# A change to a kernel

A Trainium2 kernel in raw Bass for eight cores. Each change is traced through the code before it is run; then its result is given, and at the end why.

## The inputs

From the reference program:

~~~python
kernel_name = 'mk_adaln_d1_jaxref_2048_7e5292'
~~~

The reference program's inputs, by name, type and shape, before any split over the cores:

~~~text
L0_attn_x: float32 [8, 2048, 2048]
L0_attn_Wq: float32 [2048, 2048]
L0_attn_Wk: float32 [2048, 512]
L0_attn_Wv: float32 [2048, 512]
L0_attn_Wo: float32 [2048, 2048]
L0_ffn_gate_w: float32 [2048, 6144]
L0_ffn_up_w: float32 [2048, 6144]
L0_ffn_down_w: float32 [6144, 2048]
L0_ffn_gate_scale: float32 [6144]
L0_ffn_up_scale: float32 [6144]
L0_ffn_down_scale: float32 [2048]
L0_c: float32 [8, 2048]
L0_wmod: float32 [2048, 12288]
~~~

## The kernel

This version passes the check below. Parts that the changes do not touch are left out, as marked.

~~~python
import math
from contextlib import ExitStack
import numpy as np
import concourse.bass as bass
import concourse.mybir as mybir
from concourse.bass_utils import run_bass_kernel_spmd
F32 = mybir.dt.float32
BF16 = mybir.dt.bfloat16
F8 = mybir.dt.float8e4
AF = mybir.ActivationFunctionType
ALU = mybir.AluOpType
AX = mybir.AxisListType
D = 2048
T = 2048
NK = 16
H, HK, HD = 16, 4, 128
I = 6144
NM = 48
EPS = 1e-5
QSCALE = 1.0 / math.sqrt(HD)
BIG = 1e30
SA, CA, GA_, SB, CB, GB_ = range(6)
_CACHE = {}
MODS = [(v, s) for s in range(4) for v in (SB, CB)]
MOD_STEP = [0, 1, 2, 3, 4, 5, 7, 8]
WB_SEQ = [["wv"] + [("m",) + MODS[i] for i in range(6)] + ["wq2"]
          + [("m", GA_, s) for s in range(4)],
          ["wk", "wq1"] + [("m",) + MODS[i] for i in (6, 7)] + ["wq3"]]
def attention_plan():
    plan = [[] for _ in range(262)]
    def put(tiles, first, slots):
        n = 16 * len(tiles)
        for i in range(n):
            sl = plan[first + i * slots // n]
            tile, kc = tiles[i // 16], i % 16
            if sl and sl[-1][0] == tile:
                sl[-1][2] = kc + 1
            else:
                sl.append([tile, kc, kc + 1])
    for j in range(15):
        tiles = [("q", j + 1, r) for r in range(4)]
        if j in MOD_STEP:
            tiles.append(("m",) + MODS[MOD_STEP.index(j)])
        if j == 12:
            tiles.insert(2, ("m", GA_, 0))
        if j == 13:
            tiles.insert(1, ("m", GA_, 1))
        if j == 14:
            tiles.insert(0, ("m", GA_, 2))
        put(tiles, 16 * j, 16)
    put([("m", GA_, 3)] + [("wo", t) for t in range(4)], 240, 20)
    return plan
PLAN = attention_plan()
HEAD = ([("k", tt, kh) for tt in range(2) for kh in range(4)]
        + [("v", tc) for tc in range(8, 16)]
        + [("k", tt, kh) for tt in range(2, 4) for kh in range(4)])
SA_BEHIND = {("k", 0, 3): 0, ("k", 1, 1): 1, ("k", 1, 3): 2, ("v", 9): 3,
             ("v", 11): 4, ("v", 14): 5, ("k", 2, 1): 6, ("k", 3, 1): 7}
def dense_order():
    order = [("m", CA, s) for s in range(4)]
    order += [("v", tc) for tc in range(8)]
    for tile in HEAD:
        order.append(tile)
        if tile in SA_BEHIND:
            order.append(("sa", SA_BEHIND[tile]))
    order += [("b", 0), ("b", 1)]
    order += [("q", 0, r) for r in range(4)]
    for sl in PLAN:
        order += [tile for tile, lo, hi in sl if hi == 16]
    order += [("wo", t) for t in range(4, 64)]
    return order
ORDER = dense_order()
IDX = {key: i for i, key in enumerate(ORDER)}
# ... lines 74 to 77 left out
FF_ACC = {52 + 10 * s + i: (s, i) for s in range(4) for i in range(4)}
FF_MOD = {56: 0, 66: 1, 76: 2, 86: 3}
DN_LAG = [6 * tc // 8 for tc in range(8)]
NSL = 262
def pos(b):
    return (b + 2) % 4
def key_blocks(qc):
    return min(qc + 1, 5)
def build():
    nc = bass.Bass("TRN2", target_bir_lowering=False)
    stack = ExitStack()
    def dram(name, shape, dtype, kind):
        return nc.dram_tensor(name, shape, dtype, kind=kind).ap()
    xin = dram("x", [T, D], F32, "ExternalInput")
    wq = dram("wq", [D, H * HD], F32, "ExternalInput")
# ... lines 93 to 107 left out
    BASE, LIMIT = 16640, 229344
    def sb(name, shape, dtype, off):
        size = int(np.prod(shape[1:])) * mybir.dt.size(dtype)
        assert off % 32 == 0 and off + size <= LIMIT, (name, off, size)
        return nc.alloc_sbuf_tensor_at(name, shape, dtype, offset=off)
    O_S = BASE
    id_bf = sb("id_bf", [128, 128], BF16, O_S)
# ... lines 115 to 117 left out
    csil = sb("csil", [128, 16], F32, O_S + 1600)
    gsus = sb("gsus", [128, 96], F32, O_S + 1664)
    modc = sb("modc", [128, 4, 16], F32, O_S + 2048)
    bn = sb("bn", [128, 2, 24], F32, O_S + 2304)
    mv = sb("mv", [128, 32, 2], F32, O_S + 2496)
    vare = sb("vare", [128, 32], F32, O_S + 2752)
    sd = sb("sd", [128, 32], F32, O_S + 2880)
    rstd = sb("rstd", [128, 32], F32, O_S + 3008)
    negmax = sb("negmax", [128, 2], F32, O_S + 3136)
    esum = sb("esum", [128, 2], F32, O_S + 3168)
    rsum = sb("rsum", [128, 2], F32, O_S + 3200)
    junk = sb("junk", [128, 2, 128], F32, O_S + 3232)
    bias = sb("bias", [128, 2, 4], F32, O_S + 4256)
    O_C = O_S + 4608
    csib = sb("csib", [128, 16, 128], BF16, O_C)
    wot = sb("wot", [128, 2, 512], F32, O_C)
    gacc = sb("gacc", [128, 512], F32, O_C)
    ones = sb("ones", [128, 128], F32, O_C + 2048)
    O_H = O_C + 4096
# ... lines 137 to 139 left out
    O_A = O_H + 65536
    at = sb("at", [128, 4, 16, 512], BF16, O_A)
    O_K = O_A + 65536
    k_fm = [sb("k_fm%d" % g, [128, T], BF16, off) for g, off in
            enumerate((O_A + 45056, O_A + 61440, O_K + 4096, O_K + 12288))]
# ... lines 145 to 152 left out
    O_B = O_K + 16384
    wb = sb("wb", [128, 2, 16, 512], BF16, O_B)
# ... lines 155 to 157 left out
    O_Q = O_B + 32768
    q_fm = sb("q_fm", [128, 2, 4, 512], BF16, O_Q)
    s_p = sb("s_p", [128, 3, 640], BF16, O_Q + 8192)
    s_pt = sb("s_pt", [128, 2, 5, 4, 128], BF16, O_Q + 12032)
    h2st = sb("h2st", [128, 3, 512], BF16, O_Q + 16384)
    sy = sb("sy", [128, 2, 512], BF16, O_Q + 19456)
    h2b = [sb("h2b0", [128, 16, 512], BF16, O_B),
           sb("h2b1", [128, 16, 512], BF16, O_Q)]
    wa = [sb("wa%d" % i, [128, 16, 512], BF16, off) for i, off in
          enumerate((O_Q, O_H + 49152, O_H + 32768, O_K))]
    sah = sb("sah", [128, 2, 16, 256], BF16, O_Q)
    xs = [sb("xs%d" % i, [128, D], F32, O_A + 16384 * i + 4096) for i in range(2)]
    wq0 = [sb("wq0%d" % i, [128, 8, 512], BF16, O_A + 16384 * i + 4096)
           for i in range(2)]
    xh_at = [O_A + 16384 * (2 + i // 3) + 4096 * (i % 3) for i in range(6)]
    xh_at += [O_A, O_A + 16384]
    xh1 = [sb("xh1%d" % i, [128, D], BF16, xh_at[i]) for i in range(8)]
    sarep = sb("sarep", [128, 16, 128], BF16, O_A + 32768 + 4096)
    xh2 = [sb("xh2%d" % b, [128, 4, D], BF16, off) for b, off in
           enumerate((O_Q, O_A + 32768, O_A + 49152, O_A))]
    d8 = [sb("d8%d" % i, [128, 8, 512], F8, O_B + 16384 + 4096 * i)
          for i in range(4)]
    d8.append(sb("d84", [128, 8, 512], F8, O_C))
    d8 += [sb("d8%d" % i, [128, 8, 512], F8, O_A + 49152 + 4096 * (i - 5))
           for i in range(5, 8)]
    PSf = nc.alloc_psum_tensor("PSf", [128, 4096], F32)
    def bank(i, w=512):
        return PSf[:, 512 * i:512 * i + w]
    def sem(name):
        return stack.enter_context(nc.semaphore(name))
    d_c = sem("d_c")
    d_k = sem("d_k")
    d_m = sem("d_m")
    d_x = [sem("d_x%d" % i) for i in range(2)]
    d_wa = [sem("d_wa%d" % i) for i in range(4)]
    d_sah = [sem("d_sah%d" % i) for i in range(2)]
    d_wq0 = sem("d_wq0")
    d_wb = [sem("d_wb%d" % i) for i in range(2)]
    d_wo = [sem("d_wo%d" % i) for i in range(4)]
    d_ws = sem("d_ws")
# ... lines 198 to 203 left out
    d_h2 = [sem("d_h2%d" % i) for i in range(2)]
    d_yx = [sem("d_yx%d" % i) for i in range(2)]
    d_y = [sem("d_y%d" % i) for i in range(2)]
    c_sil = sem("c_sil")
    c_rep = sem("c_rep")
    dv = sem("dv")
    ln_var = sem("ln_var")
    ln_sd = sem("ln_sd")
    ln_rs = sem("ln_rs")
    ln_xh = sem("ln_xh")
    ln_mm = sem("ln_mm")
    ln_ea = sem("ln_ea")
    ln_ed = sem("ln_ed")
    l2_mm = sem("l2_mm")
    l2_ev = sem("l2_ev")
    mod_c = sem("mod_c")
    sa_rep = sem("sa_rep")
    bias_c = sem("bias_c")
    hs_d = sem("hs_d")
    kb_d = sem("kb_d")
    kb_p = sem("kb_p")
    dt_mm = sem("dt_mm")
    dt_fr = [sem("dt_fr%d" % i) for i in range(2)]
    at_qk = sem("at_qk")
# ... lines 228 to 246 left out
    dn_ev = sem("dn_ev")
    dn_y = sem("dn_y")
    def slab(w, c0, n=512):
        return w[:, c0:c0 + n].rearrange("(c p) n -> p c n", p=128)
    def done(*tile):
        return IDX[tile] + 1
    def landed(*what):
        key = what[0] if len(what) == 1 else what
        for slot in range(2):
            if key in WB_SEQ[slot]:
                return slot, 16 * (WB_SEQ[slot].index(key) + 1)
    def x1_landed(e):
        e.wait_ge(d_x1[0], 96)
        e.wait_ge(d_x1[1], 80)
        e.wait_ge(d_x1[2], 80)
    def sync_program(e):
        e.dma_start(cvec[:, :], c_p).then_inc(d_c, 16)
        e.dma_start(gsus[:, :], gu_p).then_inc(d_c, 16)
        for n in range(16):
            if n >= 2:
                e.wait_ge(ln_xh, n - 1)
            e.dma_start(xs[n % 2][:, :],
                        xin[n * 128:(n + 1) * 128, :]).then_inc(d_x[n % 2], 16)
        def load_x(tc):
            e.dma_start(x1c[tc % 3][:, :], xin[tc * 128:(tc + 1) * 128, :]
                        ).then_inc(d_xr[tc % 3], 16)
        def store_h2(i):
            e.wait_ge(l2_ev, i + 1)
            i -= 32
            e.dma_start(h2s[:, i // 16, i % 16, :],
                        h2st[:, i % 3, :]).then_inc(d_hs[i % 3], 16)
        e.wait_ge(dt_mm, done("q", 15, 3))
        load_x(0)
        load_x(1)
        e.wait_ge(at_av, 64)
        load_x(2)
        for w in range(64):
            tc = w // 4
            if w % 4 == 3:
# ... lines 286 to 288 left out
                if 1 <= tc and tc + 2 < 16:
                    e.wait_ge(d_x1[(tc - 1) % 3], 16 * ((tc - 1) // 3 + 1))
                    e.wait_ge(ln_xh, 16 + tc)
                    load_x(tc + 2)
            if w in LN2_WO:
# ... lines 294 to 298 left out
        x1_landed(e)
        e.wait_ge(ln_xh, 32)
        for s in range(4):
            e.dma_start(ds_b[:, s, :], ds_p[:, s * 512:(s + 1) * 512]
# ... lines 303 to 311 left out
            def load_yx(t):
                g = 32 * f + t
                s, tok = t // 8, f * 1024 + t % 8 * 128
                if g >= 2:
                    e.wait_ge(dn_y, g - 1)
                e.dma_start(yx[:, g % 2, :],
                            x1s[tok:tok + 128, s * 512:(s + 1) * 512]
                            ).then_inc(d_yx[g % 2], 16)
# ... lines 320 to 331 left out
    def gpsimd_program(e):
        e.dma_start(id_bf[:, :], ident).then_inc(d_k, 16)
        e.dma_start(s_mask[:, :, :], mask).then_inc(d_m, 16)
        def load_ca(s):
            e.dma_start(wa[s][:, :, :], slab(wmod, CA * D + s * 512)
                        ).then_inc(d_wa[s], 16)
        def load_sa(i):
            if i < 2:
                e.wait_ge(dt_mm, done("m", CA, 0))
            else:
                e.wait_ge(dt_mm, done("sa", i - 2))
            e.dma_start(sah[:, i % 2, :, :], slab(wmod, SA * D + i * 256, 256)
                        ).then_inc(d_sah[i % 2], 16)
        def load_wb(slot, w, c0):
            e.dma_start(wb[:, slot, :, :], slab(w, c0)).then_inc(d_wb[slot], 16)
        def load_mod(v, s):
            load_wb(landed("m", v, s)[0], wmod, v * D + s * 512)
# ... lines 349 to 352 left out
        for i in range(5):
            load_sa(i)
        e.wait_ge(ln_xh, 16)
        for i in range(2):
            e.dma_start(wq0[i][:, :, :], wq[1024 * i:1024 * (i + 1), 0:512]
                        .rearrange("(c p) n -> p c n", p=128)).then_inc(d_wq0, 16)
        for i in range(5, 8):
            load_sa(i)
        e.wait_ge(bias_c, 2)
        load_mod(*MODS[0])
        load_wb(1, wq, 512)
        for g in range(1, 4):
            e.tensor_scalar(k_fm[g][:, :], k_fm[g][:, :], bias[:, 1, g:g + 1], None,
                            ALU.add).then_inc(kb_p, 1)
        for i in range(1, 3):
            e.wait_ge(dt_mm, done("m", *MODS[i - 1]))
            load_mod(*MODS[i])
        for i in range(3, 6):
            e.wait_ge(dt_mm, done("m", *MODS[i - 1]))
            load_mod(*MODS[i])
        e.wait_ge(dt_mm, done("m", *MODS[5]))
        load_wb(0, wq, 1024)
        e.wait_ge(dt_mm, done("q", 7, 3))
        load_mod(*MODS[6])
        e.wait_ge(dt_mm, done("m", *MODS[6]))
        load_mod(*MODS[7])
        e.wait_ge(dt_mm, done("m", *MODS[7]))
        load_wb(1, wq, 1536)
        for s in range(4):
            if s == 0:
                e.wait_ge(dt_mm, done("q", 11, 3))
            else:
                e.wait_ge(dt_mm, done("m", GA_, s - 1))
            load_mod(GA_, s)
            e.wait_ge(dt_mm, done("q", 12 + s, 3))
            e.dma_start(wos[:, s, :, :], slab(wo, s * 512)).then_inc(d_wo[s], 16)
        def load_gu(n):
            p = n % 12
            e.dma_start(gu8[:, n % 2, 0, :, :], slab(gw, p * 512)).then_inc(
                d_gu[n % 2], 16)
            e.dma_start(gu8[:, n % 2, 1, :, :], slab(uw, p * 512)).then_inc(
                d_gu[n % 2], 16)
        def load_d8(n):
            s, pc = n % 24 // 6, n % 6
            o = n - 8
            if o >= 0:
                if o % 6 == 5:
                    e.wait_ge(dn_mm, 8 * (o // 6 + 1))
                else:
                    e.wait_ge(dn_pc, 5 * (o // 6) + o % 6 + 1)
            e.dma_start(d8[n % 8][:, :, :],
                        dw[pc * 1024:(pc + 1) * 1024, s * 512:(s + 1) * 512]
                        .rearrange("(c p) n -> p c n", p=128)).then_inc(
                            d_d8[n % 8], 16)
        def load_gb(s):
            e.dma_start(ws[:, :, :], slab(wmod, GB_ * D + s * 512)).then_inc(d_ws, 16)
# ... lines 409 to 438 left out
    def tensor_program(e):
        def four(dst, chunks, dc):
            for c in range(4):
                mm = e.transpose(dst.bitcast(BF16)[:, c * 128:(c + 1) * 128],
                                 chunks[c][:, dc * 128:(dc + 1) * 128], id_bf[:, :])
            return mm
        def ln1_tile(L):
            b, dc = LN1[L]
            if dc == 0:
                e.wait_ge(ln_xh, 4 * (b + 1))
            if L >= 4:
                e.wait_ge(ln_ea if L % 2 == 0 else ln_ed, L // 2 - 1)
            k = b % 2 * 4
            four(bank(L % 4), xh1[k:k + 4], dc).then_inc(ln_mm, 1)
        def ln2_tile(i, base):
            b, dc = i // 16, i % 16
            if dc == 0:
                e.wait_ge(ln_xh, 20 + 4 * b)
            if i >= 4:
                e.wait_ge(l2_ev, i - 3)
            four(bank(base + i % 4), [xh2[b][:, c, :] for c in range(4)], dc
                 ).then_inc(l2_mm, 1)
        def dense(tile, lo=0, hi=16):
            t = IDX[tile]
            out = bank(6 + t % 2)
            if lo == 0 and t >= 2:
                e.wait_ge(dt_fr[t % 2], t // 2)
            if tile[0] == "m" and tile[1] == CA:
                s = tile[2]
                e.wait_ge(d_wa[s], 16)
                for kc in range(16):
                    mm = e.matmul(out, csib[:, kc, :], wa[s][:, kc, :],
                                  start=(kc == 0), stop=(kc == 15))
            elif tile[0] == "m":
                slot, count = landed(*tile)
                if lo == 0:
                    e.wait_ge(d_wb[slot], count)
                for kc in range(lo, hi):
                    mm = e.matmul(out, csib[:, kc, :], wb[:, slot, kc, :],
                                  start=(kc == 0), stop=(kc == 15))
            elif tile[0] == "sa":
                i = tile[1]
                e.wait_ge(d_sah[i % 2], 16 * (i // 2 + 1))
                for kc in range(16):
                    mm = e.matmul(bank(6 + t % 2, 256), csib[:, kc, :],
                                  sah[:, i % 2, kc, :],
                                  start=(kc == 0), stop=(kc == 15))
            elif tile[0] == "b":
                for kc in range(16):
                    mm = e.matmul(out, sarep[:, kc, :], wb[:, tile[1], kc, :],
                                  start=(kc == 0), stop=(kc == 15))
            elif tile[0] == "v":
                tc = tile[1]
                if tc == 0:
                    e.wait_ge(d_wb[0], 16)
                if tc % 4 == 0:
                    e.wait_ge(ln_ea, 8 * (tc // 4 + 1))
# ... lines 496 to 501 left out
            elif tile[0] == "k":
                tt, kh = tile[1:]
                if tile == ("k", 0, 0):
                    e.wait_ge(d_wb[1], 16)
                for kc in range(16):
                    mm = e.matmul(out, wb[:, 1, kc, kh * 128:(kh + 1) * 128],
                                  h[:, tt, kc, :],
                                  start=(kc == 0), stop=(kc == 15))
            elif tile[0] == "q":
                j, r = tile[1:]
                g, tt = j // 4, j % 4
                if lo == 0 and r == 0:
                    if j == 0:
                        e.wait_ge(d_wq0, 32)
                    if g == 0:
                        e.wait_ge(hs_d, 16 * (tt + 1))
                    elif tt == 0:
                        slot, count = landed("wq%d" % g)
                        e.wait_ge(d_wb[slot], count)
                for kc in range(lo, hi):
                    w = wq0[kc // 8][:, kc % 8, :] if g == 0 else wb[:, g % 2, kc, :]
# ... lines 523 to 532 left out
                                          tc % 4 * 128:(tc % 4 + 1) * 128],
                                  wos[:, s, kc, :],
                                  start=(kc == 0), stop=(kc == 15))
            if hi == 16:
                mm.then_inc(dt_mm, 1)
        e.wait_ge(d_k, 16)
        e.wait_ge(c_rep, 1)
        dense(("m", CA, 0))
        for s in range(1, 4):
            dense(("m", CA, s))
            for L in range(8 if s == 1 else 4):
                ln1_tile(L if s == 1 else 4 * s + L)
        for tc in range(8):
            dense(("v", tc))
            if tc < 4:
                for L in range(16 + 4 * tc, 20 + 4 * tc):
                    ln1_tile(L)
        for tile in HEAD:
            dense(tile)
            if tile in SA_BEHIND:
                dense(("sa", SA_BEHIND[tile]))
            if tile[:2] == ("k", 1):
                for L in range(32 + 4 * tile[2], 36 + 4 * tile[2]):
                    ln1_tile(L)
            if tile[0] == "v" and tile[1] < 12:
                for L in range(16 + 4 * tile[1], 20 + 4 * tile[1]):
                    ln1_tile(L)
        e.wait_ge(sa_rep, 1)
        for i in range(2):
            dense(("b", i))
        for r in range(4):
            dense(("q", 0, r))
        for m in range(NSL):
            todo = PLAN[m]
            if m < 256:
                j, r = m // 16, m % 4
                g, qc = j // 4, m // 4 % 16
                if m % 16 < 4:
                    q = IDX["q", j, r]
                    e.wait_ge(dt_fr[q % 2], q // 2 + 1)
                if m == 0:
                    e.wait_ge(kb_d, 1)
                    e.wait_ge(d_m, 16)
                    e.wait_ge(ln_ea, 32)
# ... lines 577 to 634 left out
        for f in range(2):
# ... lines 636 to 675 left out
            for rnd in range(24 + DN_LAG[7]):
                for tc in range(8):
# ... lines 678 to 696 left out
                    if pc == 5:
                        mm.then_inc(dn_mm, 1)
                    elif tc == 7:
                        mm.then_inc(dn_pc, 1)
    def vector_program(e):
        own = [0]
        def mark(ins):
            own[0] += 1
            ins.then_inc(dv, 1)
        def settle():
            e.wait_ge(dv, own[0])
        def spread(n):
            settle()
            mark(e.bn_aggr(mv[:, n, :], bn[:, n % 2, :]))
            settle()
            e.tensor_scalar(vare[:, n:n + 1], mv[:, n, 1:2], EPS, None,
                            ALU.add).then_inc(ln_var, 1)
        def stats(n, tile):
            for i in range(4):
                mark(e.bn_stats(bn[:, n % 2, 6 * i:6 * i + 6],
                                tile[:, 512 * i:512 * (i + 1)]))
            spread(n)
        def inverse(n):
            e.wait_ge(ln_sd, n + 1)
            mark(e.reciprocal(rstd[:, n:n + 1], sd[:, n:n + 1]))
            settle()
        def ln1_chunk(n):
            if n < 16:
                e.wait_ge(d_x[n % 2], 16 * (n // 2 + 1))
                stats(n, xs[n % 2])
        def ln1_normal(n):
            inverse(n)
            if n in (8, 12):
                e.wait_ge(ln_mm, 16 if n == 8 else 32)
            e.tensor_scalar(xh1[n % 8][:, :], xs[n % 2][:, :], mv[:, n, 0:1],
                            rstd[:, n:n + 1], ALU.subtract,
                            ALU.mult).then_inc(ln_xh, 1)
        def ln1_evict(L):
            b, dc = LN1[L]
            e.wait_ge(ln_mm, L + 1)
            e.tensor_scalar(h[:, b, dc, :], bank(L % 4).bitcast(BF16)[:, 0:512],
                            modc[:, 1, dc:dc + 1], None, ALU.mult
                            ).then_inc(ln_ed, 1)
        def diagonals(t, dst, n):
            e.wait_ge(dt_mm, t + 1)
            eye = id_bf[:, :].unsqueeze(1).broadcast_to([128, 2, 128])
            for i in range(n // 2):
                settle()
                mark(e.tensor_tensor(
                    junk[:, :, :], bank(6 + t % 2)[:, i * 256:(i + 1) * 256]
                    .rearrange("p (a b) -> p a b", a=2), eye, ALU.mult))
                settle()
                ins = e.tensor_reduce(dst[:, 2 * i:2 * i + 2], junk[:, :, :], AX.X,
                                      ALU.add)
                if i < n // 2 - 1:
                    mark(ins)
            ins.then_inc(dt_fr[t % 2], 1)
            e.wait_ge(dt_fr[t % 2], t // 2 + 1)
        def mod_columns(t, v, s):
            row = {SA: 0, CA: 1, SB: 2, CB: 3}[v]
            dst = modc[:, row, 4 * s:4 * s + 4]
            diagonals(t, dst, 4)
            if v in (CA, CB):
                e.tensor_scalar(dst, dst, 1.0, None, ALU.add).then_inc(mod_c, 1)
        def replicate(dst, src, sig):
            for kc in range(16):
                ins = e.tensor_scalar(dst[:, kc, :], id_bf[:, :], 0.0,
                                      src[:, kc:kc + 1], ALU.mult, ALU.add)
            ins.then_inc(sig, 1)
        e.wait_ge(c_sil, 1)
        e.wait_ge(d_c, 32)
        e.wait_ge(d_k, 16)
        replicate(csib, csil, c_rep)
        ln1_chunk(0)
        for n in range(4):
            ln1_chunk(n + 1)
            ln1_normal(n)
        for s in range(2):
            mod_columns(IDX["m", CA, s], CA, s)
        e.wait_ge(mod_c, 2)
        for L in range(1, 8, 2):
            ln1_evict(L)
        for n in range(4, 8):
            ln1_chunk(n + 1)
            ln1_normal(n)
        for s in range(2, 4):
            mod_columns(IDX["m", CA, s], CA, s)
            e.wait_ge(mod_c, 1 + s)
            for L in range(4 * s + 1, 4 * s + 4, 2):
                ln1_evict(L)
        for L in range(17, 32, 2):
            ln1_evict(L)
        for n in range(8, 16):
            ln1_chunk(n + 1)
            ln1_normal(n)
        def sa_columns(i):
            diagonals(IDX["sa", i], modc[:, 0, 2 * i:2 * i + 2], 2)
        for tile in HEAD:
            if tile in SA_BEHIND:
                sa_columns(SA_BEHIND[tile])
            if tile[:2] == ("k", 1):
                for L in range(33 + 4 * tile[2], 36 + 4 * tile[2], 2):
                    ln1_evict(L)
            if tile[0] == "v" and tile[1] < 12:
                for L in range(17 + 4 * tile[1], 20 + 4 * tile[1], 2):
                    ln1_evict(L)
        replicate(sarep, modc[:, 0, :], sa_rep)
        def shift(b, dc):
            e.tensor_scalar(h[:, b, dc, :], h[:, b, dc, :], modc[:, 0, dc:dc + 1],
                            None, ALU.add).then_inc(hs_d, 1)
        for dc in range(16):
            shift(0, dc)
        for i in range(2):
            diagonals(IDX["b", i], bias[:, i, :], 4)
            e.sem_inc(bias_c, 1)
        e.tensor_scalar(k_fm[0][:, :], k_fm[0][:, :], bias[:, 1, 0:1], None,
                        ALU.add).then_inc(kb_d, 1)
        def q_evict(j, r):
            t = IDX["q", j, r]
            e.wait_ge(dt_mm, t + 1)
            e.tensor_scalar(q_fm[:, j % 2, r, :], bank(6 + t % 2), -QSCALE, None,
                            ALU.mult).then_inc(dt_fr[t % 2], 1)
        def gate_row(dst, src, sg):
            settle()
            mark(e.tensor_scalar(sg, src, 0.0, 2.0, ALU.is_ge, ALU.mult))
            settle()
            return e.scalar_tensor_tensor(dst, sg, 1.0, src, ALU.subtract, ALU.mult)
        def ga_evict(t, s):
            e.wait_ge(dt_mm, t + 1)
            dst = ga_b[:, s * 512:(s + 1) * 512]
            for half in range(2):
                part = dst[:, 256 * half:256 * (half + 1)]
                src = bank(6 + t % 2)[:, 256 * half:256 * (half + 1)]
                sg = junk[:, :, :].rearrange("p a b -> p (a b)")
                ins = gate_row(part, src, sg)
                if half == 0:
                    mark(ins)
                    settle()
                else:
                    ins.then_inc(dt_fr[t % 2], 1)
                    e.wait_ge(dt_fr[t % 2], t // 2 + 1)
                mark(e.tensor_scalar(part, part, 0.25, None, ALU.max))
                settle()
                ins = e.scalar_tensor_tensor(part, sg, 1.0, part, ALU.subtract,
                                             ALU.mult)
                if half == 0:
                    mark(ins)
                else:
                    ins.then_inc(ga_ok, 1)
        def wo_evict(w):
            tc, s = w // 4, w % 4
            t = IDX["wo", w]
            x1 = x1c[tc % 3][:, s * 512:(s + 1) * 512]
            if w < 4:
                e.wait_ge(ga_ok, s + 1)
            e.wait_ge(dt_mm, t + 1)
            e.tensor_tensor(wot[:, w % 2, :], bank(6 + t % 2),
                            ga_b[:, s * 512:(s + 1) * 512],
                            ALU.mult).then_inc(dt_fr[t % 2], 1)
            e.wait_ge(dt_fr[t % 2], t // 2 + 1)
            if s == 0:
                e.wait_ge(d_xr[tc % 3], 16 * (tc // 3 + 1))
            e.tensor_tensor(x1, wot[:, w % 2, :], x1, ALU.add).then_inc(wo_x1, 1)
            e.wait_ge(wo_x1, w + 1)
            mark(e.bn_stats(bn[:, tc % 2, 6 * s:6 * s + 6], x1))
            if s == 3:
                spread(16 + tc)
        def ln2_scale(n):
            inverse(n)
            e.tensor_scalar(nmr[:, n:n + 1], mv[:, n, 0:1], rstd[:, n:n + 1], -1.0,
                            ALU.mult, ALU.mult).then_inc(ln_rs, 1)
        for r in range(4):
            for dc in range(4 * r, 4 * r + 4):
                shift(1, dc)
            q_evict(0, r)
        for m in range(NSL):
            if m < 32:
                shift(2 + m // 16, m % 16)
# ... lines 875 to 880 left out
            if 1 <= m < 257:
# ... lines 882 to 887 left out
                e.tensor_scalar(s_p[:, it % 3, 0:w], s_p[:, it % 3, 0:w],
                                rsum[:, it % 2:it % 2 + 1], None,
                                ALU.mult).then_inc(at_nm, 1)
            if m >= 7 and (m - 7) % 4 == 0 and m - 7 < 256:
                k = (m - 7) // 4
                g, qc = k // 16, k % 16
                e.wait_ge(at_av, k + 1)
                e.tensor_scalar(
                    at[:, pos(qc // 4), 4 * g:4 * g + 4,
                       qc % 4 * 128:(qc % 4 + 1) * 128],
                    bank(5).rearrange("p (a b) -> p a b", a=4),
                    bias[:, 0, g:g + 1], None, ALU.add).then_inc(at_ae, 1)
            for tile, lo, hi in PLAN[m]:
                if hi < 16:
                    continue
                if tile[0] == "q":
                    q_evict(*tile[1:])
                elif tile[0] == "wo":
                    wo_evict(tile[1])
                elif tile[1] == GA_:
                    ga_evict(IDX[tile], tile[2])
                else:
                    mod_columns(IDX[tile], *tile[1:])
        for w in range(4, 64):
            wo_evict(w)
            if w % 4 == 0:
                ln2_scale(15 + w // 4)
        ln2_scale(31)
        e.memset(ones[:, :], 1.0).then_inc(one_ok, 1)
        for f in range(2):
            for u in range(96):
# ... lines 919 to 922 left out
                e.scalar_tensor_tensor(
                    fuse[:, m, tt * 512:(tt + 1) * 512], bank(g % 2 * 2 + 1),
                    gsus[:, 48 + m:49 + m], sy[:, g % 2, :],
                    ALU.mult, ALU.mult).then_inc(gu_fu, 1)
                if f == 0 and u in FF_ACC:
                    s, i = FF_ACC[u]
# ... lines 929 to 932 left out
                    for kc in range(4 * i, 4 * i + 4):
# ... lines 934 to 941 left out
                        else:
                            e.scalar_tensor_tensor(
                                gacc[:, :], ws[:, kc, :], csil[:, kc:kc + 1],
                                gacc[:, :], ALU.mult, ALU.add).then_inc(gb_ac, 1)
                if f == 0 and u in FF_MOD:
                    s = FF_MOD[u]
# ... lines 948 to 971 left out
    def scalar_program(e):
        def root(n):
            e.wait_ge(ln_var, n + 1)
            e.sqrt(sd[:, n:n + 1], vare[:, n:n + 1]).then_inc(ln_sd, 1)
        def ln1_evict(L):
            b, dc = LN1[L]
            e.wait_ge(ln_mm, L + 1)
            e.activation(h[:, b, dc, :], bank(L % 4).bitcast(BF16)[:, 0:512],
                         AF.Identity, bias=0.0,
                         scale=modc[:, 1, dc:dc + 1]).then_inc(ln_ea, 1)
        def ln2_normal(n):
            e.wait_ge(ln_rs, n - 15)
            e.activation(xh2[n // 4 - 4][:, n % 4, :], x1c[(n - 16) % 3][:, :],
                         AF.Identity, bias=nmr[:, n:n + 1],
                         scale=rstd[:, n:n + 1]).then_inc(ln_xh, 1)
        def ln2_evict(i, base):
            b, dc = i // 16, i % 16
# ... lines 989 to 996 left out
            e.activation(dst, bank(base + i % 4).bitcast(BF16)[:, 0:512],
                         AF.Identity, bias=modc[:, 2, dc:dc + 1],
                         scale=modc[:, 3, dc:dc + 1]).then_inc(l2_ev, 1)
        def v_evict(tc):
            t = IDX["v", tc]
            e.wait_ge(dt_mm, t + 1)
            for i in range(2):
                ins = e.copy(v_two[i][:, :, tc * 128:(tc + 1) * 128],
                             bank(6 + t % 2)[:, i * 256:(i + 1) * 256]
                             .rearrange("p (a b) -> p a b", a=2))
            ins.then_inc(dt_fr[t % 2], 1)
        def k_evict(tt, kh):
            t = IDX["k", tt, kh]
            e.wait_ge(dt_mm, t + 1)
            e.copy(k_fm[kh][:, tt * 512:(tt + 1) * 512],
                   bank(6 + t % 2)).then_inc(dt_fr[t % 2], 1)
        e.wait_ge(d_c, 32)
        e.activation(csil[:, :], cvec[:, :], AF.Silu, bias=0.0,
                     scale=1.0).then_inc(c_sil, 1)
        for n in range(4):
            root(n)
        e.wait_ge(mod_c, 2)
        for L in range(0, 8, 2):
            ln1_evict(L)
        for n in range(4, 8):
            root(n)
        for s in range(2, 4):
            e.wait_ge(mod_c, 1 + s)
            for L in range(4 * s, 4 * s + 4, 2):
                ln1_evict(L)
        for tc in range(8):
            v_evict(tc)
            if tc < 4:
                ln1_evict(16 + 4 * tc)
                ln1_evict(18 + 4 * tc)
            if tc % 2 == 0:
                root(8 + tc // 2)
        for tile in HEAD:
            if tile[0] == "v":
                v_evict(tile[1])
                if tile[1] < 12:
                    ln1_evict(16 + 4 * tile[1])
                    ln1_evict(18 + 4 * tile[1])
                continue
            k_evict(*tile[1:])
            if tile[1] == 0:
                root(12 + tile[2])
            if tile[1] == 1:
                ln1_evict(32 + 4 * tile[2])
                ln1_evict(34 + 4 * tile[2])
        for m in range(258):
            if m >= 2:
                it = m - 2
                quad = it // 4
                nb = key_blocks(quad % 16)
                e.wait_ge(at_tr, it + 1)
# ... lines 1053 to 1097 left out
def _host_consts():
    i = np.arange(128)[:, None]
    j = np.arange(128)[None, :]
    mask = np.zeros((128, 2, 128), np.float32)
    mask[:, 0, :] = np.where(j > i, 0.0, BIG)
    mask[:, 1, :] = np.where(j <= i, 0.0, BIG)
    return mask, np.eye(128, dtype=np.float32)
# ... lines 1105 to 1137 left out
~~~

## The check

Each version is built for the chip and then run in the instruction-level simulator with its race detector on. The run must end, and the outputs must be finite and agree with the reference within bounds. A version can fail by a data race, a semaphore race, a deadlock, NaN or inf, wrong values, a read of memory that it has not written, or a refusal by the build. The simulator fills memory that was never written with NaN and refuses most reads of bytes that still belong to an earlier tile. The race detector takes semaphore waits and drains, with what follows from them, as order. Queue order serves between TensorE's matmuls and transposes, except in the row-tile case below; on another engine it does not order a compute instruction's write after an earlier compute instruction's read, whatever the distance. It also counts as data races, when nothing orders them, two engines on one PSUM bank and 32-partition quadrant, reads included; two matmuls from different row tiles of one tiling mode into one bank and quadrant; and two Pool instructions in which different Q7 cores both read or both write the same 16 partitions, the cores being counted from each operand's start partition. A wait on an engine's compute instruction covers its earlier compute instructions. Most reads of SBUF or PSUM bytes last written under another tensor's name are refused, padding included.

## Change 1, to the kernel above

~~~diff
--- before.py
+++ after.py
@@ -51,20 +51,17 @@
     put([("m", GA_, 3)] + [("wo", t) for t in range(4)], 240, 20)
     return plan
 PLAN = attention_plan()
-HEAD = ([("k", tt, kh) for tt in range(2) for kh in range(4)]
-        + [("v", tc) for tc in range(8, 16)]
-        + [("k", tt, kh) for tt in range(2, 4) for kh in range(4)])
-SA_BEHIND = {("k", 0, 3): 0, ("k", 1, 1): 1, ("k", 1, 3): 2, ("v", 9): 3,
-             ("v", 11): 4, ("v", 14): 5, ("k", 2, 1): 6, ("k", 3, 1): 7}
+HEAD = [t for b in range(4) for t in [("v", 4 * b + i) for i in range(4)]
+        + [("k", b, kh) for kh in range(4)]]
+SA_BEHIND = {("v", 9): 0, ("v", 11): 1, ("k", 2, 1): 2, ("k", 2, 3): 3,
+             ("v", 13): 4, ("v", 15): 5, ("k", 3, 1): 6, ("k", 3, 2): 7}
 def dense_order():
     order = [("m", CA, s) for s in range(4)]
-    order += [("v", tc) for tc in range(8)]
     for tile in HEAD:
         order.append(tile)
         if tile in SA_BEHIND:
             order.append(("sa", SA_BEHIND[tile]))
-    order += [("b", 0), ("b", 1)]
-    order += [("q", 0, r) for r in range(4)]
+    order += [("b", 1), ("b", 0)] + [("q", 0, r) for r in range(4)]
     for sl in PLAN:
         order += [tile for tile, lo, hi in sl if hi == 16]
     order += [("wo", t) for t in range(4, 64)]
@@ -127,6 +124,8 @@
     esum = sb("esum", [128, 2], F32, O_S + 3168)
     rsum = sb("rsum", [128, 2], F32, O_S + 3200)
     junk = sb("junk", [128, 2, 128], F32, O_S + 3232)
+    csilb = sb("csilb", [128, 16], BF16, O_S + 4288)
+    sab = sb("sab", [128, 16], BF16, O_S + 4320)
     bias = sb("bias", [128, 2, 4], F32, O_S + 4256)
     O_C = O_S + 4608
     csib = sb("csib", [128, 16, 128], BF16, O_C)
@@ -164,15 +163,15 @@
     h2b = [sb("h2b0", [128, 16, 512], BF16, O_B),
            sb("h2b1", [128, 16, 512], BF16, O_Q)]
     wa = [sb("wa%d" % i, [128, 16, 512], BF16, off) for i, off in
-          enumerate((O_Q, O_H + 49152, O_H + 32768, O_K))]
+          enumerate((O_Q, O_H + 16384, O_H + 32768, O_K))]
     sah = sb("sah", [128, 2, 16, 256], BF16, O_Q)
-    xs = [sb("xs%d" % i, [128, D], F32, O_A + 16384 * i + 4096) for i in range(2)]
+    xs = [sb("xs%d" % i, [128, D], F32, off) for i, off in
+          enumerate((O_A + 4096, O_A + 20480, O_H + 49152, O_H + 57344))]
     wq0 = [sb("wq0%d" % i, [128, 8, 512], BF16, O_A + 16384 * i + 4096)
            for i in range(2)]
     xh_at = [O_A + 16384 * (2 + i // 3) + 4096 * (i % 3) for i in range(6)]
     xh_at += [O_A, O_A + 16384]
     xh1 = [sb("xh1%d" % i, [128, D], BF16, xh_at[i]) for i in range(8)]
-    sarep = sb("sarep", [128, 16, 128], BF16, O_A + 32768 + 4096)
     xh2 = [sb("xh2%d" % b, [128, 4, D], BF16, off) for b, off in
            enumerate((O_Q, O_A + 32768, O_A + 49152, O_A))]
     d8 = [sb("d8%d" % i, [128, 8, 512], F8, O_B + 16384 + 4096 * i)
@@ -188,7 +187,7 @@
     d_c = sem("d_c")
     d_k = sem("d_k")
     d_m = sem("d_m")
-    d_x = [sem("d_x%d" % i) for i in range(2)]
+    d_x = [sem("d_x%d" % i) for i in range(4)]
     d_wa = [sem("d_wa%d" % i) for i in range(4)]
     d_sah = [sem("d_sah%d" % i) for i in range(2)]
     d_wq0 = sem("d_wq0")
@@ -207,6 +206,7 @@
     c_sil = sem("c_sil")
     c_rep = sem("c_rep")
     dv = sem("dv")
+    c_bf = sem("c_bf")
     ln_var = sem("ln_var")
     ln_sd = sem("ln_sd")
     ln_rs = sem("ln_rs")
@@ -216,9 +216,7 @@
     ln_ed = sem("ln_ed")
     l2_mm = sem("l2_mm")
     l2_ev = sem("l2_ev")
-    mod_c = sem("mod_c")
-    sa_rep = sem("sa_rep")
-    bias_c = sem("bias_c")
+    sa_bf = sem("sa_bf")
     hs_d = sem("hs_d")
     kb_d = sem("kb_d")
     kb_p = sem("kb_p")
@@ -250,6 +248,9 @@
         return w[:, c0:c0 + n].rearrange("(c p) n -> p c n", p=128)
     def done(*tile):
         return IDX[tile] + 1
+    def freed(e, *tile):
+        t = IDX[tile]
+        e.wait_ge(dt_fr[t % 2], t // 2 + 1)
     def landed(*what):
         key = what[0] if len(what) == 1 else what
         for slot in range(2):
@@ -263,10 +264,14 @@
         e.dma_start(cvec[:, :], c_p).then_inc(d_c, 16)
         e.dma_start(gsus[:, :], gu_p).then_inc(d_c, 16)
         for n in range(16):
-            if n >= 2:
-                e.wait_ge(ln_xh, n - 1)
-            e.dma_start(xs[n % 2][:, :],
-                        xin[n * 128:(n + 1) * 128, :]).then_inc(d_x[n % 2], 16)
+            if n == 4:
+                e.wait_ge(d_wa[3], 16)
+            if n == 6:
+                e.wait_ge(d_wb[0], 16)
+            if n >= 4:
+                e.wait_ge(ln_xh, n - 3)
+            e.dma_start(xs[n % 4][:, :],
+                        xin[n * 128:(n + 1) * 128, :]).then_inc(d_x[n % 4], 16)
         def load_x(tc):
             e.dma_start(x1c[tc % 3][:, :], xin[tc * 128:(tc + 1) * 128, :]
                         ).then_inc(d_xr[tc % 3], 16)
@@ -358,9 +363,11 @@
                         .rearrange("(c p) n -> p c n", p=128)).then_inc(d_wq0, 16)
         for i in range(5, 8):
             load_sa(i)
-        e.wait_ge(bias_c, 2)
+        e.wait_ge(dt_mm, done("b", 1))
+        load_wb(1, wq, 512)
+        e.wait_ge(dt_mm, done("b", 0))
         load_mod(*MODS[0])
-        load_wb(1, wq, 512)
+        freed(e, "b", 1)
         for g in range(1, 4):
             e.tensor_scalar(k_fm[g][:, :], k_fm[g][:, :], bias[:, 1, g:g + 1], None,
                             ALU.add).then_inc(kb_p, 1)
@@ -458,6 +465,12 @@
                 e.wait_ge(l2_ev, i - 3)
             four(bank(base + i % 4), [xh2[b][:, c, :] for c in range(4)], dc
                  ).then_inc(l2_mm, 1)
+        def columns(out, w, vec, n, lo=0, hi=16):
+            for i in range(lo * n, hi * n):
+                j, kc = i // 16, i % 16
+                mm = e.matmul(out[:, j:j + 1], w[:, kc, j * 128:(j + 1) * 128],
+                              vec[:, kc:kc + 1], start=(kc == 0), stop=(kc == 15))
+            return mm
         def dense(tile, lo=0, hi=16):
             t = IDX[tile]
             out = bank(6 + t % 2)
@@ -466,12 +479,16 @@
             if tile[0] == "m" and tile[1] == CA:
                 s = tile[2]
                 e.wait_ge(d_wa[s], 16)
-                for kc in range(16):
-                    mm = e.matmul(out, csib[:, kc, :], wa[s][:, kc, :],
-                                  start=(kc == 0), stop=(kc == 15))
+                mm = columns(out, wa[s], csilb, 4)
+            elif tile[0] == "m" and tile[1] != GA_:
+                slot, count = landed(*tile)
+                if lo == 0:
+                    e.wait_ge(d_wb[slot], count)
+                mm = columns(out, wb[:, slot], csilb, 4, lo, hi)
             elif tile[0] == "m":
                 slot, count = landed(*tile)
                 if lo == 0:
+                    e.wait_ge(c_rep, 1)
                     e.wait_ge(d_wb[slot], count)
                 for kc in range(lo, hi):
                     mm = e.matmul(out, csib[:, kc, :], wb[:, slot, kc, :],
@@ -479,14 +496,9 @@
             elif tile[0] == "sa":
                 i = tile[1]
                 e.wait_ge(d_sah[i % 2], 16 * (i // 2 + 1))
-                for kc in range(16):
-                    mm = e.matmul(bank(6 + t % 2, 256), csib[:, kc, :],
-                                  sah[:, i % 2, kc, :],
-                                  start=(kc == 0), stop=(kc == 15))
+                mm = columns(out, sah[:, i % 2], csilb, 2)
             elif tile[0] == "b":
-                for kc in range(16):
-                    mm = e.matmul(out, sarep[:, kc, :], wb[:, tile[1], kc, :],
-                                  start=(kc == 0), stop=(kc == 15))
+                mm = columns(out, wb[:, tile[1]], sab, 4)
             elif tile[0] == "v":
                 tc = tile[1]
                 if tc == 0:
@@ -536,29 +548,20 @@
             if hi == 16:
                 mm.then_inc(dt_mm, 1)
         e.wait_ge(d_k, 16)
-        e.wait_ge(c_rep, 1)
-        dense(("m", CA, 0))
-        for s in range(1, 4):
+        e.wait_ge(c_bf, 1)
+        for s in range(4):
             dense(("m", CA, s))
-            for L in range(8 if s == 1 else 4):
-                ln1_tile(L if s == 1 else 4 * s + L)
-        for tc in range(8):
-            dense(("v", tc))
-            if tc < 4:
-                for L in range(16 + 4 * tc, 20 + 4 * tc):
-                    ln1_tile(L)
+            for L in range(4 * s, 4 * s + 4):
+                ln1_tile(L)
         for tile in HEAD:
             dense(tile)
             if tile in SA_BEHIND:
                 dense(("sa", SA_BEHIND[tile]))
-            if tile[:2] == ("k", 1):
-                for L in range(32 + 4 * tile[2], 36 + 4 * tile[2]):
-                    ln1_tile(L)
-            if tile[0] == "v" and tile[1] < 12:
-                for L in range(16 + 4 * tile[1], 20 + 4 * tile[1]):
-                    ln1_tile(L)
-        e.wait_ge(sa_rep, 1)
-        for i in range(2):
+            if tile[0] == "k" and tile[1] < 3 and tile[2] >= 2:
+                for L in range(8 * tile[2] - 16, 8 * tile[2] - 8):
+                    ln1_tile(16 * (tile[1] + 1) + L)
+        e.wait_ge(sa_bf, 1)
+        for i in (1, 0):
             dense(("b", i))
         for r in range(4):
             dense(("q", 0, r))
@@ -721,14 +724,13 @@
             mark(e.reciprocal(rstd[:, n:n + 1], sd[:, n:n + 1]))
             settle()
         def ln1_chunk(n):
-            if n < 16:
-                e.wait_ge(d_x[n % 2], 16 * (n // 2 + 1))
-                stats(n, xs[n % 2])
+            e.wait_ge(d_x[n % 4], 16 * (n // 4 + 1))
+            stats(n, xs[n % 4])
         def ln1_normal(n):
             inverse(n)
             if n in (8, 12):
                 e.wait_ge(ln_mm, 16 if n == 8 else 32)
-            e.tensor_scalar(xh1[n % 8][:, :], xs[n % 2][:, :], mv[:, n, 0:1],
+            e.tensor_scalar(xh1[n % 8][:, :], xs[n % 4][:, :], mv[:, n, 0:1],
                             rstd[:, n:n + 1], ALU.subtract,
                             ALU.mult).then_inc(ln_xh, 1)
         def ln1_evict(L):
@@ -737,27 +739,15 @@
             e.tensor_scalar(h[:, b, dc, :], bank(L % 4).bitcast(BF16)[:, 0:512],
                             modc[:, 1, dc:dc + 1], None, ALU.mult
                             ).then_inc(ln_ed, 1)
-        def diagonals(t, dst, n):
+        def column_evict(tile, dst, plus=0.0):
+            t = IDX[tile]
             e.wait_ge(dt_mm, t + 1)
-            eye = id_bf[:, :].unsqueeze(1).broadcast_to([128, 2, 128])
-            for i in range(n // 2):
-                settle()
-                mark(e.tensor_tensor(
-                    junk[:, :, :], bank(6 + t % 2)[:, i * 256:(i + 1) * 256]
-                    .rearrange("p (a b) -> p a b", a=2), eye, ALU.mult))
-                settle()
-                ins = e.tensor_reduce(dst[:, 2 * i:2 * i + 2], junk[:, :, :], AX.X,
-                                      ALU.add)
-                if i < n // 2 - 1:
-                    mark(ins)
-            ins.then_inc(dt_fr[t % 2], 1)
-            e.wait_ge(dt_fr[t % 2], t // 2 + 1)
-        def mod_columns(t, v, s):
+            e.tensor_scalar(dst, bank(6 + t % 2, dst.shape[1]), plus, None,
+                            ALU.add).then_inc(dt_fr[t % 2], 1)
+        def mod_columns(v, s):
             row = {SA: 0, CA: 1, SB: 2, CB: 3}[v]
-            dst = modc[:, row, 4 * s:4 * s + 4]
-            diagonals(t, dst, 4)
-            if v in (CA, CB):
-                e.tensor_scalar(dst, dst, 1.0, None, ALU.add).then_inc(mod_c, 1)
+            column_evict(("m", v, s), modc[:, row, 4 * s:4 * s + 4],
+                         1.0 if v in (CA, CB) else 0.0)
         def replicate(dst, src, sig):
             for kc in range(16):
                 ins = e.tensor_scalar(dst[:, kc, :], id_bf[:, :], 0.0,
@@ -765,52 +755,40 @@
             ins.then_inc(sig, 1)
         e.wait_ge(c_sil, 1)
         e.wait_ge(d_c, 32)
+        e.tensor_scalar(csilb[:, :], csil[:, :], 0.0, None, ALU.add).then_inc(c_bf, 1)
+        def ln1_block(b):
+            ln1_chunk(4 * b)
+            for n in range(4 * b, 4 * b + 4):
+                if n % 4 < 3:
+                    ln1_chunk(n + 1)
+                ln1_normal(n)
+        ln1_block(0)
         e.wait_ge(d_k, 16)
         replicate(csib, csil, c_rep)
-        ln1_chunk(0)
-        for n in range(4):
-            ln1_chunk(n + 1)
-            ln1_normal(n)
-        for s in range(2):
-            mod_columns(IDX["m", CA, s], CA, s)
-        e.wait_ge(mod_c, 2)
-        for L in range(1, 8, 2):
-            ln1_evict(L)
-        for n in range(4, 8):
-            ln1_chunk(n + 1)
-            ln1_normal(n)
-        for s in range(2, 4):
-            mod_columns(IDX["m", CA, s], CA, s)
-            e.wait_ge(mod_c, 1 + s)
+        for s in range(4):
+            mod_columns(CA, s)
+            freed(e, "m", CA, s)
             for L in range(4 * s + 1, 4 * s + 4, 2):
                 ln1_evict(L)
-        for L in range(17, 32, 2):
-            ln1_evict(L)
-        for n in range(8, 16):
-            ln1_chunk(n + 1)
-            ln1_normal(n)
-        def sa_columns(i):
-            diagonals(IDX["sa", i], modc[:, 0, 2 * i:2 * i + 2], 2)
+        ln1_block(1)
         for tile in HEAD:
+            if tile[0] == "k" and tile[1] < 3 and tile[2] >= 2:
+                b, kh = tile[1:]
+                for L in range(8 * kh - 15, 8 * kh - 8, 2):
+                    ln1_evict(16 * (b + 1) + L)
+                if kh == 3 and b < 2:
+                    ln1_block(b + 2)
             if tile in SA_BEHIND:
-                sa_columns(SA_BEHIND[tile])
-            if tile[:2] == ("k", 1):
-                for L in range(33 + 4 * tile[2], 36 + 4 * tile[2], 2):
-                    ln1_evict(L)
-            if tile[0] == "v" and tile[1] < 12:
-                for L in range(17 + 4 * tile[1], 20 + 4 * tile[1], 2):
-                    ln1_evict(L)
-        replicate(sarep, modc[:, 0, :], sa_rep)
+                i = SA_BEHIND[tile]
+                column_evict(("sa", i), modc[:, 0, 2 * i:2 * i + 2])
+        freed(e, "sa", 6)
+        freed(e, "sa", 7)
+        e.tensor_scalar(sab[:, :], modc[:, 0, :], 0.0, None, ALU.add).then_inc(sa_bf, 1)
         def shift(b, dc):
             e.tensor_scalar(h[:, b, dc, :], h[:, b, dc, :], modc[:, 0, dc:dc + 1],
                             None, ALU.add).then_inc(hs_d, 1)
         for dc in range(16):
             shift(0, dc)
-        for i in range(2):
-            diagonals(IDX["b", i], bias[:, i, :], 4)
-            e.sem_inc(bias_c, 1)
-        e.tensor_scalar(k_fm[0][:, :], k_fm[0][:, :], bias[:, 1, 0:1], None,
-                        ALU.add).then_inc(kb_d, 1)
         def q_evict(j, r):
             t = IDX["q", j, r]
             e.wait_ge(dt_mm, t + 1)
@@ -865,6 +843,12 @@
             inverse(n)
             e.tensor_scalar(nmr[:, n:n + 1], mv[:, n, 0:1], rstd[:, n:n + 1], -1.0,
                             ALU.mult, ALU.mult).then_inc(ln_rs, 1)
+        for i in (1, 0):
+            column_evict(("b", i), bias[:, i, :])
+        freed(e, "b", 0)
+        freed(e, "b", 1)
+        e.tensor_scalar(k_fm[0][:, :], k_fm[0][:, :], bias[:, 1, 0:1], None,
+                        ALU.add).then_inc(kb_d, 1)
         for r in range(4):
             for dc in range(4 * r, 4 * r + 4):
                 shift(1, dc)
@@ -907,7 +891,7 @@
                 elif tile[1] == GA_:
                     ga_evict(IDX[tile], tile[2])
                 else:
-                    mod_columns(IDX[tile], *tile[1:])
+                    mod_columns(*tile[1:])
         for w in range(4, 64):
             wo_evict(w)
             if w % 4 == 0:
@@ -1015,35 +999,25 @@
                      scale=1.0).then_inc(c_sil, 1)
         for n in range(4):
             root(n)
-        e.wait_ge(mod_c, 2)
-        for L in range(0, 8, 2):
-            ln1_evict(L)
-        for n in range(4, 8):
-            root(n)
-        for s in range(2, 4):
-            e.wait_ge(mod_c, 1 + s)
+        for s in range(4):
+            freed(e, "m", CA, s)
             for L in range(4 * s, 4 * s + 4, 2):
                 ln1_evict(L)
-        for tc in range(8):
-            v_evict(tc)
-            if tc < 4:
-                ln1_evict(16 + 4 * tc)
-                ln1_evict(18 + 4 * tc)
-            if tc % 2 == 0:
-                root(8 + tc // 2)
         for tile in HEAD:
             if tile[0] == "v":
                 v_evict(tile[1])
-                if tile[1] < 12:
-                    ln1_evict(16 + 4 * tile[1])
-                    ln1_evict(18 + 4 * tile[1])
+                if tile[1] == 8:
+                    for n in range(12, 16):
+                        root(n)
                 continue
-            k_evict(*tile[1:])
-            if tile[1] == 0:
-                root(12 + tile[2])
-            if tile[1] == 1:
-                ln1_evict(32 + 4 * tile[2])
-                ln1_evict(34 + 4 * tile[2])
+            tt, kh = tile[1:]
+            k_evict(tt, kh)
+            if tt < 2 and kh < 2:
+                for n in range(4 * tt + 4 + 2 * kh, 4 * tt + 6 + 2 * kh):
+                    root(n)
+            if tt < 3 and kh >= 2:
+                for L in range(8 * kh - 16, 8 * kh - 8, 2):
+                    ln1_evict(16 * (tt + 1) + L)
         for m in range(258):
             if m >= 2:
                 it = m - 2
~~~

### Trace

1. The hunks in order.
 - HEAD becomes four blocks of `v` 4b..4b+3 then `k` b; SA_BEHIND is remapped; `b` 1 precedes `b` 0.
 - New `csilb` (O_S+4288) and `sab` (O_S+4320).
 - `wa[1]` moves to O_H+16384; `xs` becomes four buffers, two at O_H+49152 and O_H+57344; `sarep` goes.
 - `d_x` has four semaphores; `c_bf`, `sa_bf` appear; `mod_c`, `sa_rep`, `bias_c` go; `freed` is added.
 - sync: x loads run four deep with waits on `d_wa[3]`, `d_wb[0]`.
 - gpsimd: `bias_c` is replaced by `done("b", ..)` and `freed`.
 - tensor: `columns` makes [128,1] outputs in bank 6/7; LN tiles are re-interleaved.
 - vector: `diagonals` is replaced by `column_evict`; LN runs in blocks.
 - scalar: `root` and evictions are regrouped.

2. Do the small tensors collide? `junk` ends at 3232+1024 = 4256, `bias` at 4288, `csilb` at 4320, `sab` at 4352, and O_C starts at 4608. Lines 115 to 117 are left out; the printed offsets show no overlap.

3. Who writes `csilb` and `sab` first? Vector waits `c_sil`, writes `csilb`, increments `c_bf`; TensorE has `e.wait_ge(c_bf, 1)`. `sab` is written after `freed(e, "sa", 6)` and `freed(e, "sa", 7)`, and TensorE waits `sa_bf`. `csib` is now read only by GA_ tiles, which wait `c_rep` at lo == 0. All three closed.

4. Tile indices, by hand: CA 0-3, v0-3 4-7, k0 8-11, v4-7 12-15, k1 16-19, v8 20, v9 21, sa0 22, v10 23, v11 24, sa1 25, k20 26, k21 27, sa2 28, k22 29, k23 30, sa3 31, v12 32, v13 33, sa4 34, v14 35, v15 36, sa5 37, k30 38, k31 39, sa6 40, k32 41, sa7 42, k33 43, b1 44, b0 45, q0 46-49. TensorE's issue order in its HEAD loop matches.

5. Is `columns` legal and right? lhsT is [128,128] bf16, rhs [128,1] bf16, output one fp32 column: out[m] = sum of W[k, 128j+m]·vec[k], the same quantity that the diagonal used to pick. Do the four groups in one bank break each other? Each start clears the bits of the whole bank, and the Trainium skill's PSUM page says only bits, not data, are cleared. Column j has its sixteenth matmul before column j+1 starts, so no open group is hit. A plan slice lo..hi maps to i in 4lo..4hi, in the same sequence; other matmuls between slices shown here go to other banks, and the next dense tile starts only after hi = 16.

6. `xs` reuse. Load n = 4 into xs[0] waits `ln_xh` 1, which is normal(0), after that chunk's stats; n = 9 waits 6; n = 15 waits 12. `d_x[n % 4]` expects 16·(n//4+1): n = 4 expects 32, n = 15 expects 64. Each later increment follows vector's earlier wait through `ln_xh`. The `d_wb[0]` wait for 16 at n = 6 precedes x 15, hence the later MODS[0] load, so no foreign increment meets it.

7. Do xs[2] and xs[3] clash with h[3]? Evictions of L = 48..63 wait `ln_mm`; tile 48 waits `ln_xh` 16, so every xs read is done. Does `wa[1]` clash with h[1]? L = 16 is transposed after CA1 on TensorE, and evictions wait `ln_mm` 17 or more. `sah` over `wa[0]` keeps its `done("m", CA, 0)` wait. `wq0` over xs[0], xs[1] keeps `ln_xh` 16. k_fm[0] at O_A+45056 begins where xh1[2] ends; k_fm[1] at O_A+61440 begins where xh1[5] ends.

8. Can the first phase deadlock? Vector does block 0 with roots 0-3, then CA0. TensorE issues CA0, L0-3, CA1, L4-7; L4 needs `ln_ea` 1, which scalar gives after `freed("m", CA, 0)`, itself given by vector. CA2 needs `dt_fr[0]` 1. Evict L = 4s+1 reads modc columns after `freed(e, "m", CA, s)`, closing the same-engine read after write.

9. Middle phase. Vector's block 1 needs roots 4-7, which scalar gives after k00 and k01. TensorE reaches those needing only block 0. L16-23 come after k02, wait `ln_xh` 8, and are evicted by vector at (k,0,2): 8·2−15 = 1 gives 17, 19, 21, 23; scalar takes 16..22. Block 2 needs roots 8-11 after k10 and k11; these need h[1], evicted before block 2. Normal(8) waits `ln_mm` 16, normal(12) waits 32: both already issued by TensorE.

10. Last phase. Block 3 needs roots 12-15, placed at v8. Does sa0 block v8? It is index 22, after v8 and v9; v11 (24) waits for sa0 to be freed, after block 3. Scalar roots precede its v9 eviction, so no cycle. At k23 vector evicts L57..63 before freeing sa3: TensorE issues those transposes after sa3 but needs only indices 28 and 29 freed beforehand; v13 (33) waits for sa3 later. Closed.

11. gpsimd: load_sa(4) needs sa2 done, then `ln_xh` 16, wq0, then load_sa(5) needs sa3. sa4 finds its slab loaded earlier. No cycle. wq1 overwrites `wk` only after b1, the final reader; MODS[0] overwrites `wv` after b0. Is k_fm[3] complete for the Pool add? b0 (45) waited `dt_fr[1]` 22, which includes k33 (43). `bias[:, 1]` is closed by `freed(e, "b", 1)`, `dt_fr[0]` 23.

12. Removed waits. `diagonals` ended by waiting `dt_fr`; its later readers now include the sab write (freed sa7, which covers earlier vector instructions), the k_fm[0] add (freed b0, b1), and scalar's LN2 evictions of modc rows 2 and 3, reached through `ln_rs`, issued later on vector, then `ln_xh` and `l2_mm`. Part of ln2_evict is left out; the printed chain suffices.

13. shift(0) writes h[0] after freed sa7: its matmul (42) follows all h[0] and h[1] readers. shift(3) comes after b0 is done, past k33's read of h[3].

14. Banks: LN evens go to scalar on banks 0 and 2, odds to vector on 1 and 3; dense tiles alternate 6 and 7 under `dt_fr`. Shared `dt_fr` increments by scalar and vector are serialised, since tile t+2 waits for tile t.

15. Weighing: no fault was found. The riskiest new access is xs[2]/xs[3] inside h[3], closed by `e.wait_ge(ln_xh, 4 * (b + 1))` ahead of the transposes, then `ln_mm`. Remaining doubt lies in unprinted layout lines. The forecast is that the version will pass.

Verdict before the run: it passes the check (chance of passing: 84 in 100).

### Result

The version passed the check.

## Why change 1 passed

A near version deadlocked:

~~~text
DeadlockException: Deadlock detected!
simulate(): machine quiescent with 5 timeline(s) still parked — deadlock:
  Core 0: ACT waits for PE, PE waits for ACT.
  Core 0: ACT is stuck at I-22571 (EventSemaphore, just before kernel.py:988): dt_mm (Sem164) is 24 and must be >= 25. PE I-1701 (Matmult, kernel.py:510) would add 1, but comes 16 instructions after I-1685, where PE is stuck; 161 more instructions would add to it.
  Core 0: PE is stuck at I-1685 (EventSemaphore, just before kernel.py:510): dt_fr0 (Sem165) is 11 and must be >= 12. ACT I-22573 (TensorCopy, kernel.py:988) would add 1, but comes 2 instructions after I-22571, where ACT is stuck; 81 more instructions would add to it.
[cut]
~~~

From that version to this one:

~~~diff
--- before.py
+++ after.py
@@ -55,5 +55,5 @@
         + [("k", b, kh) for kh in range(4)]]
 SA_BEHIND = {("v", 9): 0, ("v", 11): 1, ("k", 2, 1): 2, ("k", 2, 3): 3,
-             ("v", 13): 4, ("v", 15): 5, ("k", 3, 0): 6, ("k", 3, 1): 7}
+             ("v", 13): 4, ("v", 15): 5, ("k", 3, 1): 6, ("k", 3, 2): 7}
 def dense_order():
     order = [("m", CA, s) for s in range(4)]
@@ -1007,11 +1007,14 @@
             if tile[0] == "v":
                 v_evict(tile[1])
+                if tile[1] == 8:
+                    for n in range(12, 16):
+                        root(n)
                 continue
             tt, kh = tile[1:]
             k_evict(tt, kh)
-            if tt < 3 and kh < 2:
+            if tt < 2 and kh < 2:
                 for n in range(4 * tt + 4 + 2 * kh, 4 * tt + 6 + 2 * kh):
                     root(n)
-            elif tt < 3:
+            if tt < 3 and kh >= 2:
                 for L in range(8 * kh - 16, 8 * kh - 8, 2):
                     ln1_evict(16 * (tt + 1) + L)
~~~

The easiest place to break is the hand-off around block 3. Vector runs `ln1_block(b + 2)` at k(1,3), before it evicts sa0 (tile 22). `inverse(12)` there waits `ln_sd` 13, which only ScalarE's `root(12)` gives. TensorE's v11 (tile 24) reuses tile 22's bank and waits `dt_fr[0]` 12, whose twelfth increment is sa0's eviction.

This version calls `root(n)` for 12 to 15 under `if tile[1] == 8:`, after v8's eviction and before v11's. The near version's `if tt < 3 and kh < 2:` put them after the evictions of k(2,0) and k(2,1), tiles 26 and 27, behind v11.

The message fits: `dt_mm` is 24, so tiles 0 to 23 are done and ACT waits for v11. `dt_fr0` is 11, so even tiles 0 to 20 are freed and sa0 is not. The tool names ACT I-22573 as the next adder, but by the code the missing increment is Vector's. Vector's own line is cut, but the code settles it: with ACT held at v11, the first unmet wait ahead of sa0's eviction is the one in `inverse(12)`. The rule is the code's: semaphore waits on in-order queues. The near diff also moves sa6 and sa7; that move alone is not run.

On a chip. No chip run of this version is shown, and a pass in the simulator leaves that open.

The trace in hindsight. The forecast was right. Step 10 decided it: "v11 (24) waits for sa0 to be freed, after block 3. Scalar roots precede its v9 eviction". That is the cycle of the near run, and its closing line is the one that differs. Tile indices, `dt_fr` 22 and 23, `d_x` 32 and 64 recount correctly. Step 15 called xs[2]/xs[3] inside h[3] the riskiest access; the near run points to the roots instead. Steps 2, 7 and 12 rest partly on left-out lines (small tensors, the layout of `h`, `ln2_evict`); the pass settles those doubts for the simulator.

To carry over. When tiles sharing two PSUM banks are reordered and evicted by two engines, walk each evictor's queue and check that what it waits for before freeing a bank is issued by the other engine ahead of that engine's eviction of the bank's next tile.
